# Input and output layouts moved to the host: x, h0, weights, bias and result arrive already arranged by partition, and the on-chip transposes of x and h0 go away

A Trainium2 kernel in raw Bass, reviewed for correctness before it was run.

## The reference

~~~python
import numpy as np
import jax
import jax.numpy as jnp
def _softmax(x, axis=-1):
    return jax.nn.softmax(x, axis=axis)
def _gelu(x):
    return jax.nn.gelu(x, approximate=True)
def _silu(x):
    return jax.nn.silu(x)
def _sigmoid(x):
    return jax.nn.sigmoid(x)
def _layernorm(x, axis=-1, eps=1e-05):
    m = jnp.mean(x, axis=axis, keepdims=True)
    v = jnp.var(x, axis=axis, keepdims=True)
    return (x - m) / jnp.sqrt(v + eps)
def _scatter_add(tgt, idx, src, axis=0):
    return tgt.at[idx].add(src)
def _segment_sum(src, seg, n):
    return jax.ops.segment_sum(src, seg, n)
kernel_name = 'mk_cond_resid_d1_seqx_r2_26c2ff'
def setup_inputs(seed: int=0):
    np.random.seed(seed)
    _w = jnp.asarray
    def _rec_inputs():
        import jax
        import jax.numpy as jnp
        _rk = jax.random.key(seed)
        x = -0.000125 + 0.9999 * jax.random.normal(jax.random.fold_in(_rk, 1), (32, 512, 512), jnp.float32)
        _lenS = 512 - jax.random.randint(jax.random.fold_in(_rk, 7), (32,), 0, max(1, 512 // 4) + 1, jnp.int32)
        _lenS2 = 512 - jax.random.randint(jax.random.fold_in(_rk, 8), (32,), 0, max(1, 512 // 4) + 1, jnp.int32)
        cond_1024 = -0.00493535 + 1.00056 * jax.random.normal(jax.random.fold_in(_rk, 11), (32, 512), jnp.float32)
        return (x, cond_1024)
    x, cond_1024 = _rec_inputs()
    def _L0_cond_setup():
        import jax, jax.numpy as jnp
        import numpy as np
        import math
        N, T, D, H = (64, 256, 512, 512)
        def lstm_forward(x, h0, Wx, Wh, b):
            Hd = h0.shape[1]
            xW = jnp.einsum('ntd,dg->ntg', x, Wx) + b
            c0 = jnp.zeros_like(h0)
            def step(carry, xw_t):
                prev_h, prev_c = carry
                a = xw_t + prev_h @ Wh
                i = jax.nn.sigmoid(a[:, :Hd])
                f = jax.nn.sigmoid(a[:, Hd:2 * Hd])
                o = jax.nn.sigmoid(a[:, 2 * Hd:3 * Hd])
                g = jnp.tanh(a[:, 3 * Hd:])
                next_c = f * prev_c + i * g
                next_h = o * jnp.tanh(next_c)
                return ((next_h, next_c), next_h)
            (_, _), hs = jax.lax.scan(step, (h0, c0), jnp.swapaxes(xW, 0, 1))
            return jnp.swapaxes(hs, 0, 1)
        key = jax.random.key(seed)
        k1, k2, k3, k4 = jax.random.split(key, 4)
        x = jax.random.normal(k1, (N, T, D), dtype=jnp.float32)
        h0 = jax.random.normal(k2, (N, H), dtype=jnp.float32)
        Wx = jax.random.normal(k3, (D, 4 * H), dtype=jnp.float32) / math.sqrt(D)
        Wh = jax.random.normal(k4, (H, 4 * H), dtype=jnp.float32) / math.sqrt(H)
        b = jnp.zeros((4 * H,), dtype=jnp.float32)
        return {'x': x, 'h0': h0, 'Wx': Wx, 'Wh': Wh, 'b': b}
    _L0_cond_all = _L0_cond_setup()
    _L0_cond_in = {k: v for k, v in _L0_cond_all.items() if k in ('Wx', 'Wh', 'b')}
    del _L0_cond_all
    return {'x': x, 'cond_1024': cond_1024, 'L0_cond_Wx': _L0_cond_in['Wx'], 'L0_cond_Wh': _L0_cond_in['Wh'], 'L0_cond_b': _L0_cond_in['b']}
def reference(x, cond_1024, L0_cond_Wx, L0_cond_Wh, L0_cond_b):
    import jax
    import jax.numpy as jnp
    def _L0_cond_ref(x, h0, Wx, Wh, b):
        import jax, jax.numpy as jnp
        import numpy as np
        import math
        N, T, D, H = (64, 256, 512, 512)
        def lstm_forward(x, h0, Wx, Wh, b):
            Hd = h0.shape[1]
            xW = jnp.einsum('ntd,dg->ntg', x, Wx) + b
            c0 = jnp.zeros_like(h0)
            def step(carry, xw_t):
                prev_h, prev_c = carry
                a = xw_t + prev_h @ Wh
                i = jax.nn.sigmoid(a[:, :Hd])
                f = jax.nn.sigmoid(a[:, Hd:2 * Hd])
                o = jax.nn.sigmoid(a[:, 2 * Hd:3 * Hd])
                g = jnp.tanh(a[:, 3 * Hd:])
                next_c = f * prev_c + i * g
                next_h = o * jnp.tanh(next_c)
                return ((next_h, next_c), next_h)
            (_, _), hs = jax.lax.scan(step, (h0, c0), jnp.swapaxes(xW, 0, 1))
            return jnp.swapaxes(hs, 0, 1)
        return lstm_forward(x, h0, Wx, Wh, b)
    x = x + _L0_cond_ref(x, cond_1024, L0_cond_Wx, L0_cond_Wh, L0_cond_b)
    return x
_drawn_inputs = setup_inputs
def setup_inputs(seed=0):
    import zlib
    import numpy as np
    out = dict(_drawn_inputs(seed))
    spreads = {'L0_cond_b': (0.0, 0.1)}
    factors = {}
    for name, (base, spread) in spreads.items():
        noise = np.random.default_rng([zlib.crc32(name.encode()), seed]).standard_normal(out[name].shape)
        drawn = base * np.exp(spread * noise) if base else spread * noise
        out[name] = jnp.asarray(drawn.astype(out[name].dtype))
    for name, factor in factors.items():
        out[name] = (out[name] * factor).astype(out[name].dtype)
    return out
~~~

## The kernel before

This version passed the check below.

Parts that the change does not touch are left out, as marked.

~~~python
from contextlib import ExitStack
import numpy as np
import concourse.bass as bass
from concourse import mybir
F32 = mybir.dt.float32
F32R = mybir.dt.float32r
F16 = mybir.dt.float16
I32 = mybir.dt.int32
ALU = mybir.AluOpType
ACT = mybir.ActivationFunctionType
AX = mybir.AxisListType
def lstm_residual(nc, x, h0, Wx, Wh, bias, out):
    B, T, D = x.shape
    H = h0.shape[1]
    G = 4 * H
    P = 128
    NJ = H // P
    C = P
    NCH = D // P
    L = 32
    ZW = 4 * C
    HW = ZW // 2
    TB = P // B
    NB = T // TB
    NQ = T // 2
    BODY = 2
    NF = 7
    MANT = 23
    EXP_ONE = 127
    TOP_X = 12
    TOP_W = 13
    TOP_H = 14
    H_TOP = 12
    LOW_FIELD = EXP_ONE - 30
    ctx = ExitStack()
    with ctx:
        def sb(name, shape, dt=F32):
            return ctx.enter_context(nc.sbuf_tensor(name, shape, dt))
        def bank(name):
            return ctx.enter_context(nc.psum_tensor(name, [P, 512], F32))
        def sem(name):
            return ctx.enter_context(nc.semaphore(name))
        wx_hi = sb("wx_hi", [P, NF, 2, NJ * HW], F16)
        wx_lo = sb("wx_lo", [P, NF, 2, NJ * HW], F16)
        wh_hi = sb("wh_hi", [P, NCH, G], F16)
        wh_lo = sb("wh_lo", [P, NCH, G], F16)
        wx_raw = sb("wx_raw", [P, NCH, G])
        wh_raw = sb("wh_raw", [P, NCH, G])
        t1 = sb("t1", [P, 2, G // 2])
        t3 = sb("t3", [P, 2, G // 2])
        bias_bc = sb("bias_bc", [P, ZW])
        bias_d = sb("bias_d", [P, HW])
        x_in = sb("x_in", [P, 2, TB, C])
        x_abs = sb("x_abs", [P, TB * C], F16)
        x_T = sb("x_T", [P, NCH, TB, B])
        forms = sb("forms", [P, 2, 16, 2 * B])
        x0_T = forms[:, 1, 8:16].rearrange("p (ch t) s -> p ch (t s)", ch=NCH).rearrange("p ch (t b) -> p ch t b", b=B)
        x_hi = sb("x_hi", [P, 2, 8, 2 * B], F16)
        x_lo = sb("x_lo", [P, 2, 8, 2 * B], F16)
        p5 = sb("p5", [P, HW])
        x_res = sb("x_res", [P, 2, TB, C])
        y = sb("y", [P, 2, TB, C])
        h0_in = sb("h0_in", [P, C])
        h_T = sb("h_T", [P, NCH, B])
        act = sb("act", [P, ZW])
        gc = sb("gc", [P, 2, 2, C // 2])
        igfc = sb("igfc", [P, 2, 2, C // 2])
        tanh_c = sb("tanh_c", [P, C])
        h32 = sb("h32", [P, C])
        h_hi = sb("h_hi", [P, C], F16)
        h_lo = sb("h_lo", [P, C], F16)
        hT_hi = sb("hT_hi", [P, NCH, B], F16)
        hT_lo = sb("hT_lo", [P, NCH, B], F16)
        wsum = sb("wsum", [P, 2, NCH])
        wmax = sb("wmax", [P, 2])
        wmax_all = sb("wmax_all", [P, 2])
# ... lines 77 to 92 left out
        Z = [bank(f"Z{s}") for s in range(TB)]
# ... lines 94 to 115 left out
        wmax_done = sem("wmax_done")
        wmax_shared = sem("wmax_shared")
        wfield_done = sem("wfield_done")
        wfield_c_done = sem("wfield_c_done")
        w_scale_done = sem("w_scale_done")
        tables_done = sem("tables_done")
        h_turned = sem("h_turned")
        zeros_set = sem("zeros_set")
        c_cleared = sem("c_cleared")
        bias_d_done = sem("bias_d_done")
        xmax_done = sem("xmax_done")
        xmax_seen = sem("xmax_seen")
        xmax_shared = sem("xmax_shared")
        xfield_done = sem("xfield_done")
        xfield_n_done = sem("xfield_n_done")
        zs_done = sem("zs_done")
        scales_done = sem("scales_done")
        scales_seen = sem("scales_seen")
        h_scale_set = sem("h_scale_set")
        z_unscale_set = sem("z_unscale_set")
        x_turned = sem("x_turned")
        x_scaled = sem("x_scaled")
        s1_done = sem("s1_done")
        s2_done = sem("s2_done")
        s3_done = sem("s3_done")
        s4_done = sem("s4_done")
        x_hi_cut = sem("x_hi_cut")
        x_lo_cut = sem("x_lo_cut")
        banks_opened = sem("banks_opened")
        bias_placed = sem("bias_placed")
        raw_done = sem("raw_done")
        z_scaled = sem("z_scaled")
        run_set = sem("run_set")
# ... lines 149 to 164 left out
        h_hi_done = sem("h_hi_done")
        hT_hi_done = sem("hT_hi_done")
        h32_done = sem("h32_done")
        h_lo_done = sem("h_lo_done")
        hT_lo_done = sem("hT_lo_done")
        y_done = sem("y_done")
        x_view = x.rearrange("b t (j c) -> j b t c", j=NJ)
        out_view = out.rearrange("b t (j c) -> j b t c", j=NJ)
        wx_view = Wx.rearrange("(j ch l) g -> ch j l g", j=NJ, ch=NCH)
        wh_view = Wh.rearrange("(j ch l) g -> ch j l g", j=NJ, ch=NCH)
        bias_view = bias.rearrange("(g j c) -> j g c", g=4, j=NJ)
        h0_view = h0.rearrange("b (j c) -> j b c", j=NJ)
        HC = C // 2
        HG = G // 2
        W_ORDER = ((0, "B11"), (1, "B21"), (4, "T1"), (5, "T2"), (6, "T3"), (2, "B22"), (3, "T4"))
        W_NAMED = {name: k for k, name in W_ORDER}
        CUT = {(k, cp): cp * NF + place for cp in range(2) for place, (k, _) in enumerate(W_ORDER)}
        WX_ARRIVE = (0, 2, 1, 3)
        WX_NTH = {ch: n + 1 for n, ch in enumerate(WX_ARRIVE)}
        def half(tile, a):
            return tile[:, a * HC:(a + 1) * HC]
        def half_gates(tile, a):
            return tile.rearrange("p (g a c) -> p a g c", g=4, a=2)[:, a]
        def by_tile(w):
            return w.rearrange("p (g j c) -> p j g c", g=4, j=NJ)
        def half_by_tile(w):
            return w.rearrange("p (g j c) -> p j g c", g=2, j=NJ)
# ... lines 192 to 197 left out
        def forms_of_pair(r, e):
            return forms[:, r].rearrange("p (k e) s -> p e k s", e=2)[:, e]
        def x_scale(r, cp):
            return scales[:, r, cp:cp + 1].bitcast(F32)
        def z_scale(r):
            return scales[:, r, 3:4].bitcast(F32)
        def row_scale(cp):
            return w_scale[:, cp:cp + 1].bitcast(F32)
        def wh_scale():
            return w_scale[:, 2:3].bitcast(F32)
        FIRST_PAIR = TB // 2
        def nth(q):
            return q - (FIRST_PAIR - 1)
        def taken(q):
            return (not isinstance(q, int) or q >= FIRST_PAIR) and within(q, NQ)
        def load_weights(engine, raw, view, loaded, chunks, tiles):
            for ch in chunks:
                for j in tiles:
                    engine.dma_start(raw[L * j:L * j + L, ch], view[ch, j]).then_inc(loaded[ch], 16)
        TURNS = (0, 2, 1, 3)
        def started(value):
            return not isinstance(value, int) or value > 0
        def first(n):
            return isinstance(n, int) and n == 0
        def within(value, end):
            return not isinstance(value, int) or value < end
        def run_blocks(engine, block):
            def body(i):
                for r in range(BODY):
                    block(i, i * BODY + r, r)
            last = NB // BODY
            body(0)
            with engine.Fori(1, last - 3) as i:
                body(i)
            for i in range(last - 3, last):
                body(i)
        block_ctx = ctx.enter_context(nc.Block())
        @block_ctx.sync
        def _(sp):
            def load_x(n, r):
                for j in range(NJ):
                    sp.dma_start(x_in[L * j:L * j + B, r], x_view[j, :, bass.ds(n * TB, TB), :]).then_inc(x_loaded[r], 16)
            def load_res(n, r):
                for j in range(NJ):
                    sp.dma_start(x_res[L * j:L * j + B, r], x_view[j, :, bass.ds(n * TB, TB), :]).then_inc(res_loaded[r], 16)
            load_weights(sp, wx_raw, wx_view, wx_loaded, WX_ARRIVE, TURNS)
            for j in range(NJ):
                sp.dma_start(h0_in[L * j:L * j + B], h0_view[j]).then_inc(h0_loaded, 16)
            load_x(1, 1)
            load_weights(sp, wh_raw, wh_view, wh_loaded, range(NCH), TURNS)
            load_res(0, 0)
            for n in range(3):
                sp.wait_ge(x_turned, n + 1)
                sp.wait_ge(xmax_done, n + 1)
                load_x(n + 2, n % 2)
            def block(i, n, r):
                if within(n + 5, NB):
                    sp.wait_ge(x_turned, n + 4)
                    sp.wait_ge(xmax_done, n + 4)
                    load_x(n + 5, 1 - r)
                if within(n + 1, NB):
                    if started(n):
                        sp.wait_ge(y_done, n * TB)
                    load_res(n + 1, 1 - r)
                if isinstance(n, int) and n == NB - 1:
                    sp.wait_ge(y_done, T - 1)
                    for j in range(NJ):
                        sp.dma_start(out_view[j, :, T - TB:T - 1, :], y[L * j:L * j + B, r, 0:TB - 1]).then_inc(y_stored[r], 16)
                    sp.wait_ge(y_done, T)
                    for j in range(NJ // 2):
                        sp.dma_start(out_view[j, :, T - 1, :], y[L * j:L * j + B, r, TB - 1]).then_inc(y_stored[r], 16)
                else:
                    sp.wait_ge(y_done, n * TB + TB)
                    for j in range(NJ):
                        sp.dma_start(out_view[j, :, bass.ds(n * TB, TB), :], y[L * j:L * j + B, r]).then_inc(y_stored[r], 16)
            run_blocks(sp, block)
            sp.wait_ge(y_stored[0], 16 * NJ * (NB // 2))
            sp.wait_ge(y_stored[1], 16 * NJ * (NB // 2 + 1))
        @block_ctx.tensor
        def _(pe):
            def add(out, lhsT, rhs, last=False):
                return nc.tensor.matmul(out, lhsT, rhs, start=False, stop=last, skip_group_check=True)
            pe.wait_ge(zeros_set, 2)
            for b in Z + run + extra:
                for j in range(NJ):
                    mm = nc.tensor.matmul(b[L * j:L * j + B, :], hT_hi[:, 0, :],
                                          x_lo[:, 0].rearrange("p k s -> p (k s)"), start=True, stop=True)
                mm.then_inc(banks_opened, 1)
            pe.wait_ge(bias_placed, TB)
            pe.wait_ge(x_turned, 1)
            for ch in WX_ARRIVE:
                pe.wait_ge(wx_loaded[ch], 16 * NJ)
                raw = by_tile(wx_raw[:, ch])
                for s in range(TB):
                    for j in range(NJ):
                        mm = add(Z[s][L * j:L * j + B, :], x0_T[:, ch, s, :], raw[:, j])
                mm.then_inc(raw_done, 1)
            pe.wait_ge(h_turned, 1)
            for ch in range(NCH):
                pe.wait_ge(wh_loaded[ch], 16 * NJ)
                raw = by_tile(wh_raw[:, ch])
                for j in range(NJ):
                    mm = add(Z[0][L * j:L * j + B, :], h_T[:, ch, :], raw[:, j], ch == NCH - 1)
            mm.then_inc(z_done, 1)
            def product(k, q, e, b, col, chunks=(0, 1)):
                f, odd = x_form[k]
                for cp in chunks:
                    if isinstance(q, int) and q == FIRST_PAIR:
                        pe.wait_ge(wx_lo_cut, CUT[k, cp] + 1)
                    for xp, wp in ((x_hi, wx_hi), (x_hi, wx_lo), (x_lo, wx_hi)):
                        for j in range(NJ):
                            mm = add(b[L * j:L * j + B, col * HW:(col + 1) * HW], xp[:, e, 2 * f + cp, odd * B:(odd + 1) * B],
                                     half_by_tile(wp[:, k, cp])[:, j])
                return mm
            def first_product(q, e):
                pe.wait_ge(x_lo_cut, nth(q))
                pe.wait_ge(run_set, nth(q))
                product(0, q, e, run[e], 0).then_inc(p1_done, 1)
            def second_products(q, e):
                pe.wait_ge(c11_set, nth(q))
                product(5, q, e, run[e], 0)
                product(1, q, e, Z[2 * e], 0).then_inc(p2_done, 1)
                pe.wait_ge(extra_set, nth(q))
                return product(4, q, e, extra[e], 0, (0,))
            def third_products(q, e):
                pe.wait_ge(c12_set, nth(q))
                product(6, q, e, run[e], 0).then_inc(p7_done, 1)
                product(2, q, e, Z[2 * e], 1)
                return product(4, q, e, extra[e], 0, (1,))
            def last_product(q, e):
                pe.wait_ge(c21_set, nth(q))
                pe.wait_ge(c22_set, nth(q))
                return product(3, q, e, Z[2 * e + 1], 0)
            def recurrent_part(t, s):
                for part, ht in enumerate((hT_hi, hT_lo)):
                    for ch in range(NCH):
                        if part == 0 and ch % 2 == 0:
                            pe.wait_ge(hT_hi_done, 2 * t - 1 + ch // 2)
                        if part == 1 and ch == 0:
                            pe.wait_ge(hT_lo_done, t)
                        if part == 0 and isinstance(t, int) and t == 1:
                            pe.wait_ge(wh_lo_cut, ch + 1)
                        for w in ((wh_hi, wh_lo) if part == 0 else (wh_hi,)):
                            for j in range(NJ):
                                mm = add(Z[s][L * j:L * j + B, :], ht[:, ch, :], by_tile(w[:, ch])[:, j],
                                         part == 1 and ch == NCH - 1)
                mm.then_inc(z_done, 1)
            def block(n):
                for s in range(TB):
                    t = n * TB + s
                    q, e = 2 * n + s // 2, s // 2
                    if started(t):
                        if isinstance(t, int) and t < TB:
                            pe.wait_ge(z_scaled, t)
                        if s % 2 == 0 and taken(q):
                            pe.wait_ge(c12_added, nth(q))
                        recurrent_part(t, s)
                    if s % 2 == 0:
                        if taken(q + 1):
                            mm = third_products(q + 1, 1 - e)
                            mm.then_inc(p5_done, 1)
                        if taken(q + 2):
                            first_product(q + 2, e)
                    else:
                        if taken(q + 2):
                            second_products(q + 2, e)
                        if taken(q + 1):
                            mm = last_product(q + 1, 1 - e)
                            mm.then_inc(slot_done, 1)
            block(0)
            with pe.Fori(1, NB - 2) as n:
                block(n)
            block(NB - 2)
            block(NB - 1)
        @block_ctx.scalar
        def _(sc):
            def sum_of_x(n, r, count):
                sc.wait_ge(x_loaded[r], 16 * NJ * count)
                if started(n):
                    sc.wait_ge(xmax_shared, n)
                nc.scalar.activation(x_abs[:, :], x_in[:, r].rearrange("p t c -> p (t c)"), ACT.Abs,
                                     accum_out=xmax[:, :]).then_inc(xmax_done, 1)
            def scale_x(n, r):
                sc.wait_ge(x_turned, n + 1)
                sc.wait_ge(scales_done, n + 1)
                if started(n - 2):
                    sc.wait_ge(x_lo_cut, nth(2 * n - 3))
                for cp in range(2):
                    nc.scalar.activation(forms[:, r, 0:8].rearrange("p (f cp e) s -> p cp f (e s)", f=2, cp=2)[:, cp],
                                         x_T[:, :, :, :].rearrange("p (f cp) t b -> p cp f (t b)", cp=2)[:, cp], ACT.Copy,
                                         scale=x_scale(r, cp)).then_inc(x_scaled, 1)
            def cut_x_hi(q, n, r, e):
                sc.wait_ge(s4_done, n)
                if started(nth(q - 2)):
                    sc.wait_ge(slot_done, nth(q - 2))
                nc.scalar.activation(x_hi[:, e], forms_of_pair(r, e), ACT.Copy).then_inc(x_hi_cut, 1)
            def set_run(q, e, r):
                if started(nth(q - 2)):
                    sc.wait_ge(c22_set, nth(q - 2))
                nc.scalar.activation(run[e][:, 0:HW], bias_bc[:, 0:HW], ACT.Copy, scale=z_scale(r)).then_inc(run_set, 1)
            def set_extra(q, e, r):
                if started(nth(q - 2)):
                    sc.wait_ge(p5_taken, nth(q - 2))
                nc.scalar.activation(extra[e][:, 0:HW], bias_d[:, :], ACT.Copy, scale=z_scale(r)).then_inc(extra_set, 1)
            def set_c11(q, e):
                sc.wait_ge(p1_done, nth(q))
# ... lines 404 to 420 left out
            def gates(t, s):
                scale = 1.0 if isinstance(t, int) and t == 0 else z_unscale
                for a in range(2):
                    nc.scalar.activation(half_gates(act, a)[:, 0:2], half_gates(Z[s], a)[:, 0:2],
# ... lines 425 to 428 left out
                                     ACT.Sigmoid, scale=scale).then_inc(gates_done, 1)
            def tanh_of_c(t):
                for a in range(2):
                    sc.wait_ge(c_done, 2 * t + 1 + a)
                    nc.scalar.activation(half(tanh_c, a), gc[:, a, 1], ACT.Tanh).then_inc(gates_done, 1)
            for j in range(NJ):
                sc.dma_start(x_in[L * j:L * j + B, 0], x_view[j, :, 0:TB, :]).then_inc(x_loaded[0], 16)
            for j in range(NJ):
                sc.dma_start(bias_bc[L * j:L * j + B].rearrange("p (g c) -> p g c", g=4),
                             bias_view[j].partition_broadcast(B)).then_inc(bias_loaded, 16)
            sc.wait_ge(c_cleared, 1)
            nc.scalar.activation(tanh_c[:, 0:1], gc[:, 0, 1, 0:1], ACT.Sigmoid)
            sc.wait_ge(bias_loaded, 16 * NJ)
            sc.wait_ge(banks_opened, 8)
            for s in range(TB):
                nc.scalar.activation(Z[s][:, :], bias_bc[:, :], ACT.Copy).then_inc(bias_placed, 1)
            sum_of_x(0, 0, 1)
            def cut_wx_hi(cp, *forms_cut):
                for name in forms_cut:
                    k = W_NAMED[name]
                    made = {"T1": t1_made, "T2": t2_made, "T3": t3_made, "T4": t4_made}.get(name)
                    if made is not None:
                        sc.wait_ge(made, cp + 1)
                    nc.scalar.activation(wx_hi[:, k, cp], w_form[k][:, cp], ACT.Copy, scale=row_scale(cp)).then_inc(wx_hi_cut, 1)
            def cut_wh_hi(ch):
                nc.scalar.activation(wh_hi[:, ch], wh_raw[:, ch], ACT.Copy, scale=wh_scale()).then_inc(wh_hi_cut, 1)
            def sum_of_wx(ch):
                sc.wait_ge(wx_loaded[ch], 16 * NJ)
                nc.scalar.activation(wh_hi[:, ch], wx_raw[:, ch], ACT.Abs, accum_out=wsum[:, 0, ch:ch + 1]).then_inc(wx_summed, 1)
            def sum_of_wh(ch):
                sc.wait_ge(wh_loaded[ch], 16 * NJ)
                nc.scalar.activation(wh_lo[:, ch], wh_raw[:, ch], ACT.Abs, accum_out=wsum[:, 1, ch:ch + 1]).then_inc(wh_summed, 1)
            def scale_raw(s):
                sc.wait_ge(raw_done, NCH)
                sc.wait_ge(scales_done, 1)
                nc.scalar.activation(Z[s][:, :], Z[s][:, :], ACT.Copy, scale=z_scale(0)).then_inc(z_scaled, 1)
            sum_of_wx(0)
            sum_of_wx(2)
# ... lines 467 to 498 left out
            sum_of_x(2, 0, 2)
            def block(i, n, r):
                for s in range(TB):
                    if not first(n) or s > 0:
                        sc.wait_ge(z_done, n * TB + s + 1)
                        gates(n * TB + s, s)
                        tanh_of_c(n * TB + s)
# ... lines 506 to 531 left out
                    if s == 3:
                        if within(2 * n + 4, NQ):
                            cut_x_hi(2 * n + 4, n + 2, r, 0)
                        if within(2 * n + 3, NQ):
                            set_c12(2 * n + 3, 1)
                        if within(2 * n + 4, NQ):
                            set_run(2 * n + 4, 0, r)
                            set_extra(2 * n + 4, 0, r)
                        if within(n + 1, NB):
                            set_z_unscale(n + 1, 1 - r)
            run_blocks(sc, block)
            sc.wait_ge(y_done, T)
            for j in range(NJ // 2, NJ):
                sc.dma_start(out_view[j, :, T - 1, :], y[L * j:L * j + B, 1, TB - 1]).then_inc(y_stored[1], 16)
        @block_ctx.vector
        def _(v):
            def turn_x(n, r, count):
                v.wait_ge(x_loaded[r], 16 * NJ * count)
                if started(n - 1):
                    v.wait_ge(x_scaled, 2 * (n - 1))
                x_turn = x0_T if isinstance(n, int) and n == 0 else x_T
                nc.vector.transpose(x_turn[:, :, :, :].rearrange("p ch t b -> p t ch b"),
                                    x_in[:, r].rearrange("p t (ch l) -> p t ch l", ch=NCH)).then_inc(x_turned, 1)
            def first_forms(n, r):
                v.wait_ge(x_scaled, 2 * n)
                if isinstance(n, int) and n == 1:
                    v.wait_ge(raw_done, NCH)
                nc.vector.tensor_tensor(form(r, 2, 0), form(r, 0, 1), form(r, 1, 1), ALU.add).then_inc(s1_done, 1)
                nc.vector.tensor_tensor(form(r, 3, 0), form(r, 0, 0), form(r, 0, 1), ALU.subtract).then_inc(s3_done, 1)
            def last_forms(n, r):
                v.wait_ge(s1_done, n)
                nc.vector.tensor_tensor(form(r, 2, 1), form(r, 2, 0), form(r, 0, 0), ALU.subtract).then_inc(s2_done, 1)
                v.wait_ge(s3_done, n)
# ... lines 565 to 569 left out
            def add_extra(q, e):
                v.wait_ge(p5_taken, nth(q))
                v.wait_ge(c12_set, nth(q))
                nc.vector.tensor_tensor(Z[2 * e][:, HW:], Z[2 * e][:, HW:], p5[:, :], ALU.add).then_inc(c12_added, 1)
                v.wait_ge(c21_set, nth(q))
                nc.vector.tensor_tensor(Z[2 * e + 1][:, HW:], run[e][:, 0:HW], p5[:, :], ALU.add).then_inc(c22_set, 1)
            def field_of_sum(n, r):
                v.wait_ge(xmax_shared, n + 1)
# ... lines 578 to 583 left out
            def scale_of_z(n):
                v.wait_ge(xfield_n_done, n + 1)
                nc.vector.tensor_scalar(zs[:, :], xfield_n[:, :], zs_of_x[:, :], zs_of_h[:, :],
                                        ALU.add, ALU.min).then_inc(zs_done, 1)
            def scales_of_block(n, r):
                v.wait_ge(zs_done, n + 1)
                if started(n - 1):
                    v.wait_ge(z_unscale_set, n - 1)
                nc.vector.scalar_tensor_tensor(scales[:, r], scale_mul[:, :], zs[:, :], scale_add[:, :],
                                               ALU.mult, ALU.add).then_inc(scales_done, 1)
            def scale_block(n, r):
                field_of_sum(n, r)
# ... lines 596 to 602 left out
            def scale_of_rows(cp):
# ... lines 604 to 610 left out
                nc.vector.tensor_scalar(w_scale[:, cp:cp + 1], row_field[:, cp:cp + 1], -1.0,
                                        float((2 * EXP_ONE + TOP_W) << MANT), ALU.mult, ALU.add).then_inc(row_scale_done, 1)
            def largest_weight(k):
                v.wait_ge((wx_summed, wh_summed)[k], NCH)
                nc.vector.tensor_reduce(wmax[:, k:k + 1], wsum[:, k], AX.X, ALU.max).then_inc(wmax_done, 1)
            def weight_scale(k):
# ... lines 617 to 621 left out
                nc.vector.tensor_scalar(wfield_c[:, k:k + 1], wfield[:, k:k + 1], float(LOW_FIELD << MANT), None,
                                        ALU.max).then_inc(wfield_c_done, 1)
                v.wait_ge(wfield_c_done, k + 1)
                nc.vector.tensor_scalar(w_scale[:, at:at + 1], wfield_c[:, k:k + 1], -1.0,
                                        float((2 * EXP_ONE + top) << MANT), ALU.mult, ALU.add).then_inc(w_scale_done, 1)
            def make_t1(cp):
                v.wait_ge(wx_loaded[cp], 16 * NJ)
                nc.vector.tensor_tensor(t1[:, cp], w_block(0, 1)[:, cp], w_block(0, 0)[:, cp], ALU.subtract).then_inc(t1_made, 1)
            def make_t3(cp):
                v.wait_ge(wx_loaded[2 + cp], 16 * NJ)
                nc.vector.tensor_tensor(t3[:, cp], w_block(1, 1)[:, cp], w_block(0, 1)[:, cp], ALU.subtract).then_inc(t3_made, 1)
            def make_t2(cp):
                v.wait_ge(raw_done, WX_NTH[cp])
                v.wait_ge(wx_summed, WX_NTH[cp])
                v.wait_ge(t1_made, cp + 1)
                v.wait_ge(t3_made, cp + 1)
                nc.vector.tensor_tensor(w_block(0, 1)[:, cp], t3[:, cp], w_block(0, 0)[:, cp], ALU.add).then_inc(t2_made, 1)
            def make_t4(cp):
                v.wait_ge(raw_done, WX_NTH[2 + cp])
                v.wait_ge(t2_made, cp + 1)
                v.wait_ge(wx_lo_cut, CUT[1, cp] + 1)
# ... lines 643 to 659 left out
            def scale_tables():
                v.wait_ge(w_scale_done, 2)
                nc.vector.tensor_scalar(zs_of_x[:, :], w_scale[:, 3:4], float((EXP_ONE + TOP_X) << MANT), None,
                                        ALU.add).then_inc(tables_done, 1)
                nc.vector.tensor_scalar(zs_of_h[:, :], w_scale[:, 2:3], float(H_TOP << MANT), None,
                                        ALU.add).then_inc(tables_done, 1)
                nc.vector.tensor_scalar(scale_add[:, 0:3], w_scale[:, 0:3], -1.0, float(EXP_ONE << MANT),
                                        ALU.mult, ALU.add).then_inc(tables_done, 1)
                v.wait_ge(tables_done, 7)
            def scales_from_weights():
# ... lines 670 to 673 left out
                set_h_scale(0, 0)
            def prepare():
                nc.vector.memset(hT_hi[:, 0, :], 0.0).then_inc(zeros_set, 1)
                nc.vector.memset(x_lo[:, 0], 0.0).then_inc(zeros_set, 1)
                nc.vector.memset(gc[:, :, 1], 0.0).then_inc(c_cleared, 1)
                constant_tables()
                turn_x(0, 0, 1)
                v.wait_ge(bias_loaded, 16 * NJ)
                nc.vector.tensor_tensor(bias_d[:, :], bias_bc[:, HW:], bias_bc[:, 0:HW], ALU.subtract).then_inc(bias_d_done, 1)
                make_t1(0)
                make_t3(0)
                scale_of_rows(0)
                make_t2(0)
# ... lines 687 to 691 left out
                scale_of_rows(1)
                largest_weight(0)
                make_t2(1)
                cut_wx_lo(0, "B22", "T4")
                cut_wx_lo(1, "B11", "B21")
                make_t4(1)
                v.wait_ge(h0_loaded, 16 * NJ)
                nc.vector.transpose(h_T[:, :, :], h0_in[:, :].rearrange("p (ch l) -> p ch l", ch=NCH)).then_inc(h_turned, 1)
                weight_scale(0)
                turn_x(1, 1, 1)
                cut_wx_lo(1, "T1", "T2", "T3", "B22", "T4")
                largest_weight(1)
                step(0)
                cut_wh_lo(0)
                first_forms(1, 1)
                last_forms(1, 1)
# ... lines 708 to 724 left out
            def first_c(t):
                v.wait_ge(igfc_done, 3 * t + 2)
                nc.vector.tensor_tensor(gc[:, 0, 1], igfc[:, 0, 1], igfc[:, 0, 0], ALU.add).then_inc(c_done, 1)
            def last_products(t):
                v.wait_ge(gates_done, 7 * t + 4)
                nc.vector.tensor_tensor(igfc[:, 1], half_gates(act, 1)[:, 0:2], gc[:, 1], ALU.mult).then_inc(igfc_done, 1)
            def last_c(t):
                v.wait_ge(igfc_done, 3 * t + 3)
                nc.vector.tensor_tensor(gc[:, 1, 1], igfc[:, 1, 1], igfc[:, 1, 0], ALU.add).then_inc(c_done, 1)
            def step(t):
                first_products(t)
# ... lines 736 to 758 left out
                nc.vector.scalar_tensor_tensor(h_lo[:, :], h32[:, :], h_scale[:, :], h_hi[:, :],
                                               ALU.mult, ALU.subtract).then_inc(h_lo_done, 1)
                v.wait_ge(h_lo_done, t + 1)
                nc.vector.transpose(hT_lo[:, :, :], h_lo[:, :].rearrange("p (ch l) -> p ch l", ch=NCH)).then_inc(hT_lo_done, 1)
            def add_x(i, s, r):
                if s == 0:
                    v.wait_ge(res_loaded[r], (i + 1) * (16 * NJ))
                    if started(i):
                        v.wait_ge(y_stored[r], i * (16 * NJ))
                nc.vector.tensor_tensor(y[:, r, s], h32[:, :], x_res[:, r, s], ALU.add).then_inc(y_done, 1)
            def block(i, n, r):
                for s in range(TB):
                    if not first(n) or s > 0:
                        step(n * TB + s)
                    if first(n) and s == 0:
                        turn_x(2, 0, 2)
                        scale_block(2, 0)
                    if s == 3 and within(n + 3, NB):
                        field_of_sum(n + 3, 1 - r)
                    add_x(i, s, r)
                    if s == 3 and within(n + 3, NB):
                        negate_field(n + 3)
                    if s == 0:
                        if taken(2 * n + 1):
                            add_extra(2 * n + 1, 1)
                        if within(n + 2, NB) and not first(n):
                            first_forms(n + 2, r)
                    if s == 1:
                        if first(n):
                            first_forms(n + 2, r)
                        if within(2 * n + 3, NQ):
                            cut_x_lo(2 * n + 3, 1 - r, 1)
                        if within(n + 3, NB):
                            turn_x(n + 3, 1 - r, i + 2 + r)
                    if s == 2:
                        if within(2 * n + 2, NQ):
                            add_extra(2 * n + 2, 0)
                        if within(n + 2, NB):
                            last_forms(n + 2, r)
                        if within(n + 1, NB):
                            set_h_scale(n + 1, 1 - r)
                    if s == 3:
                        if within(n + 3, NB):
                            scale_of_z(n + 3)
                        if within(2 * n + 4, NQ):
                            cut_x_lo(2 * n + 4, r, 0)
                        if within(n + 3, NB):
                            scales_of_block(n + 3, 1 - r)
            prepare()
# ... lines 808 to 810 left out
        def _(pool):
            def share_xmax(n, r):
                pool.wait_ge(xmax_done, n + 1)
                if started(n - 1):
                    pool.wait_ge(scales_done, n - 1)
                pool.sem_inc(xmax_seen, 1)
                nc.gpsimd.partition_all_reduce(xmax_all[:, r:r + 1], xmax[:, :], P, bass.bass_isa.ReduceOp.max).then_inc(xmax_shared, 1)
            share_xmax(0, 0)
            for k in range(2):
                pool.wait_ge(wmax_done, k + 1)
                nc.gpsimd.partition_all_reduce(wmax_all[:, k:k + 1], wmax[:, k:k + 1], P,
                                               bass.bass_isa.ReduceOp.max).then_inc(wmax_shared, 1)
                if k == 0:
                    share_xmax(1, 1)
            share_xmax(2, 0)
            def block(i, n, r):
                if within(n + 3, NB):
                    share_xmax(n + 3, 1 - r)
            run_blocks(pool, block)
def kernel(x, cond_1024, L0_cond_Wx, L0_cond_Wh, L0_cond_b):
    import concourse.bacc as bacc
    from concourse.bass_utils import run_bass_kernel_spmd
    nc = bacc.Bacc("TRN2", target_bir_lowering=False, num_devices=1)
    given = {"x": x, "h0": cond_1024, "Wx": L0_cond_Wx, "Wh": L0_cond_Wh, "bias": L0_cond_b}
    arrays = {f"in_{name}": np.ascontiguousarray(a) for name, a in given.items()}
    ins = [nc.dram_tensor(name, a.shape, mybir.dt.from_np(a.dtype), kind="ExternalInput").ap()
           for name, a in arrays.items()]
    y = nc.dram_tensor("out_y", arrays["in_x"].shape, F32, kind="ExternalOutput").ap()
    lstm_residual(nc, *ins, y)
    return run_bass_kernel_spmd(nc, [arrays], core_ids=[0]).results[0]["out_y"]
~~~

## The change

The host now arranges every DRAM tensor in the order in which the chip holds it, so that each block of x, each weight chunk and each stored block but the last is one 128-partition DMA instead of four 32-partition ones. The Vector engine therefore drops `turn_x` and the transpose of h0. `x_T` becomes a two-slot buffer filled straight by DMA, and the semaphore counts shrink to match one DMA per transfer.

~~~diff
--- before.py
+++ after.py
@@ -8,21 +8,17 @@
 I32 = mybir.dt.int32
 ALU = mybir.AluOpType
 ACT = mybir.ActivationFunctionType
 AX = mybir.AxisListType
-def lstm_residual(nc, x, h0, Wx, Wh, bias, out):
-    B, T, D = x.shape
-    H = h0.shape[1]
-    G = 4 * H
-    P = 128
-    NJ = H // P
-    C = P
-    NCH = D // P
+def lstm_residual(nc, x_rows, x_cols, h0_cols, Wx, Wh, bias, out):
+    NB, P, TB, C = x_rows.shape
+    NCH, _, G = Wx.shape
+    NJ = 4
     L = 32
+    B = P // NJ
+    T = NB * TB
     ZW = 4 * C
     HW = ZW // 2
-    TB = P // B
-    NB = T // TB
     NQ = T // 2
     BODY = 2
     NF = 7
     MANT = 23
@@ -49,19 +45,16 @@
         t1 = sb("t1", [P, 2, G // 2])
         t3 = sb("t3", [P, 2, G // 2])
         bias_bc = sb("bias_bc", [P, ZW])
         bias_d = sb("bias_d", [P, HW])
-        x_in = sb("x_in", [P, 2, TB, C])
         x_abs = sb("x_abs", [P, TB * C], F16)
-        x_T = sb("x_T", [P, NCH, TB, B])
+        x_T = sb("x_T", [P, 2, NCH, TB, B])
         forms = sb("forms", [P, 2, 16, 2 * B])
-        x0_T = forms[:, 1, 8:16].rearrange("p (ch t) s -> p ch (t s)", ch=NCH).rearrange("p ch (t b) -> p ch t b", b=B)
         x_hi = sb("x_hi", [P, 2, 8, 2 * B], F16)
         x_lo = sb("x_lo", [P, 2, 8, 2 * B], F16)
         p5 = sb("p5", [P, HW])
         x_res = sb("x_res", [P, 2, TB, C])
         y = sb("y", [P, 2, TB, C])
-        h0_in = sb("h0_in", [P, C])
         h_T = sb("h_T", [P, NCH, B])
         act = sb("act", [P, ZW])
         gc = sb("gc", [P, 2, 2, C // 2])
         igfc = sb("igfc", [P, 2, 2, C // 2])
@@ -118,9 +111,8 @@
         wfield_done = sem("wfield_done")
         wfield_c_done = sem("wfield_c_done")
         w_scale_done = sem("w_scale_done")
         tables_done = sem("tables_done")
-        h_turned = sem("h_turned")
         zeros_set = sem("zeros_set")
         c_cleared = sem("c_cleared")
         bias_d_done = sem("bias_d_done")
         xmax_done = sem("xmax_done")
@@ -132,9 +124,8 @@
         scales_done = sem("scales_done")
         scales_seen = sem("scales_seen")
         h_scale_set = sem("h_scale_set")
         z_unscale_set = sem("z_unscale_set")
-        x_turned = sem("x_turned")
         x_scaled = sem("x_scaled")
         s1_done = sem("s1_done")
         s2_done = sem("s2_done")
         s3_done = sem("s3_done")
@@ -167,14 +158,9 @@
         h32_done = sem("h32_done")
         h_lo_done = sem("h_lo_done")
         hT_lo_done = sem("hT_lo_done")
         y_done = sem("y_done")
-        x_view = x.rearrange("b t (j c) -> j b t c", j=NJ)
-        out_view = out.rearrange("b t (j c) -> j b t c", j=NJ)
-        wx_view = Wx.rearrange("(j ch l) g -> ch j l g", j=NJ, ch=NCH)
-        wh_view = Wh.rearrange("(j ch l) g -> ch j l g", j=NJ, ch=NCH)
-        bias_view = bias.rearrange("(g j c) -> j g c", g=4, j=NJ)
-        h0_view = h0.rearrange("b (j c) -> j b c", j=NJ)
+        bias_view = bias.rearrange("(j w) -> j w", j=NJ)
         HC = C // 2
         HG = G // 2
         W_ORDER = ((0, "B11"), (1, "B21"), (4, "T1"), (5, "T2"), (6, "T3"), (2, "B22"), (3, "T4"))
         W_NAMED = {name: k for k, name in W_ORDER}
@@ -209,13 +195,13 @@
         def nth(q):
             return q - (FIRST_PAIR - 1)
         def taken(q):
             return (not isinstance(q, int) or q >= FIRST_PAIR) and within(q, NQ)
-        def load_weights(engine, raw, view, loaded, chunks, tiles):
+        def load_weights(engine, raw, given, loaded, chunks):
             for ch in chunks:
-                for j in tiles:
-                    engine.dma_start(raw[L * j:L * j + L, ch], view[ch, j]).then_inc(loaded[ch], 16)
-        TURNS = (0, 2, 1, 3)
+                engine.dma_start(raw[:, ch], given[ch]).then_inc(loaded[ch], 16)
+        def flat(block):
+            return block.rearrange("p t c -> p (t c)")
         def started(value):
             return not isinstance(value, int) or value > 0
         def first(n):
             return isinstance(n, int) and n == 0
@@ -234,46 +220,40 @@
         block_ctx = ctx.enter_context(nc.Block())
         @block_ctx.sync
         def _(sp):
             def load_x(n, r):
-                for j in range(NJ):
-                    sp.dma_start(x_in[L * j:L * j + B, r], x_view[j, :, bass.ds(n * TB, TB), :]).then_inc(x_loaded[r], 16)
+                sp.dma_start(x_T[:, r].rearrange("p ch t b -> p (ch t b)"), x_cols[n]).then_inc(x_loaded[r], 16)
             def load_res(n, r):
-                for j in range(NJ):
-                    sp.dma_start(x_res[L * j:L * j + B, r], x_view[j, :, bass.ds(n * TB, TB), :]).then_inc(res_loaded[r], 16)
-            load_weights(sp, wx_raw, wx_view, wx_loaded, WX_ARRIVE, TURNS)
-            for j in range(NJ):
-                sp.dma_start(h0_in[L * j:L * j + B], h0_view[j]).then_inc(h0_loaded, 16)
+                sp.dma_start(flat(x_res[:, r]), flat(x_rows[n])).then_inc(res_loaded[r], 16)
+            load_weights(sp, wx_raw, Wx, wx_loaded, WX_ARRIVE)
+            sp.dma_start(h_T[:, :, :].rearrange("p ch b -> p (ch b)"), h0_cols).then_inc(h0_loaded, 16)
             load_x(1, 1)
-            load_weights(sp, wh_raw, wh_view, wh_loaded, range(NCH), TURNS)
+            load_weights(sp, wh_raw, Wh, wh_loaded, range(NCH))
             load_res(0, 0)
-            for n in range(3):
-                sp.wait_ge(x_turned, n + 1)
-                sp.wait_ge(xmax_done, n + 1)
-                load_x(n + 2, n % 2)
+            sp.wait_ge(raw_done, NCH)
+            sp.wait_ge(xmax_done, 1)
+            load_x(2, 0)
+            sp.wait_ge(x_scaled, 2)
+            load_x(3, 1)
             def block(i, n, r):
-                if within(n + 5, NB):
-                    sp.wait_ge(x_turned, n + 4)
-                    sp.wait_ge(xmax_done, n + 4)
-                    load_x(n + 5, 1 - r)
+                if within(n + 4, NB):
+                    sp.wait_ge(x_scaled, 2 * (n + 2))
+                    load_x(n + 4, r)
                 if within(n + 1, NB):
                     if started(n):
                         sp.wait_ge(y_done, n * TB)
                     load_res(n + 1, 1 - r)
                 if isinstance(n, int) and n == NB - 1:
                     sp.wait_ge(y_done, T - 1)
-                    for j in range(NJ):
-                        sp.dma_start(out_view[j, :, T - TB:T - 1, :], y[L * j:L * j + B, r, 0:TB - 1]).then_inc(y_stored[r], 16)
+                    sp.dma_start(flat(out[n, :, 0:TB - 1]), flat(y[:, r, 0:TB - 1])).then_inc(y_stored[r], 16)
                     sp.wait_ge(y_done, T)
-                    for j in range(NJ // 2):
-                        sp.dma_start(out_view[j, :, T - 1, :], y[L * j:L * j + B, r, TB - 1]).then_inc(y_stored[r], 16)
+                    sp.dma_start(out[n, 0:P // 2, TB - 1], y[0:P // 2, r, TB - 1]).then_inc(y_stored[r], 16)
                 else:
                     sp.wait_ge(y_done, n * TB + TB)
-                    for j in range(NJ):
-                        sp.dma_start(out_view[j, :, bass.ds(n * TB, TB), :], y[L * j:L * j + B, r]).then_inc(y_stored[r], 16)
+                    sp.dma_start(flat(out[n]), flat(y[:, r])).then_inc(y_stored[r], 16)
             run_blocks(sp, block)
-            sp.wait_ge(y_stored[0], 16 * NJ * (NB // 2))
-            sp.wait_ge(y_stored[1], 16 * NJ * (NB // 2 + 1))
+            sp.wait_ge(y_stored[0], 16 * (NB // 2))
+            sp.wait_ge(y_stored[1], 16 * (NB // 2 + 2))
         @block_ctx.tensor
         def _(pe):
             def add(out, lhsT, rhs, last=False):
                 return nc.tensor.matmul(out, lhsT, rhs, start=False, stop=last, skip_group_check=True)
@@ -283,19 +263,19 @@
                     mm = nc.tensor.matmul(b[L * j:L * j + B, :], hT_hi[:, 0, :],
                                           x_lo[:, 0].rearrange("p k s -> p (k s)"), start=True, stop=True)
                 mm.then_inc(banks_opened, 1)
             pe.wait_ge(bias_placed, TB)
-            pe.wait_ge(x_turned, 1)
+            pe.wait_ge(x_loaded[0], 16)
             for ch in WX_ARRIVE:
-                pe.wait_ge(wx_loaded[ch], 16 * NJ)
+                pe.wait_ge(wx_loaded[ch], 16)
                 raw = by_tile(wx_raw[:, ch])
                 for s in range(TB):
                     for j in range(NJ):
-                        mm = add(Z[s][L * j:L * j + B, :], x0_T[:, ch, s, :], raw[:, j])
+                        mm = add(Z[s][L * j:L * j + B, :], x_T[:, 0, ch, s, :], raw[:, j])
                 mm.then_inc(raw_done, 1)
-            pe.wait_ge(h_turned, 1)
+            pe.wait_ge(h0_loaded, 16)
             for ch in range(NCH):
-                pe.wait_ge(wh_loaded[ch], 16 * NJ)
+                pe.wait_ge(wh_loaded[ch], 16)
                 raw = by_tile(wh_raw[:, ch])
                 for j in range(NJ):
                     mm = add(Z[0][L * j:L * j + B, :], h_T[:, ch, :], raw[:, j], ch == NCH - 1)
             mm.then_inc(z_done, 1)
@@ -371,21 +351,20 @@
             block(NB - 1)
         @block_ctx.scalar
         def _(sc):
             def sum_of_x(n, r, count):
-                sc.wait_ge(x_loaded[r], 16 * NJ * count)
+                sc.wait_ge(x_loaded[r], 16 * count)
                 if started(n):
                     sc.wait_ge(xmax_shared, n)
-                nc.scalar.activation(x_abs[:, :], x_in[:, r].rearrange("p t c -> p (t c)"), ACT.Abs,
+                nc.scalar.activation(x_abs[:, :], x_T[:, r].rearrange("p ch t b -> p (ch t b)"), ACT.Abs,
                                      accum_out=xmax[:, :]).then_inc(xmax_done, 1)
             def scale_x(n, r):
-                sc.wait_ge(x_turned, n + 1)
                 sc.wait_ge(scales_done, n + 1)
                 if started(n - 2):
                     sc.wait_ge(x_lo_cut, nth(2 * n - 3))
                 for cp in range(2):
                     nc.scalar.activation(forms[:, r, 0:8].rearrange("p (f cp e) s -> p cp f (e s)", f=2, cp=2)[:, cp],
-                                         x_T[:, :, :, :].rearrange("p (f cp) t b -> p cp f (t b)", cp=2)[:, cp], ACT.Copy,
+                                         x_T[:, r].rearrange("p (f cp) t b -> p cp f (t b)", cp=2)[:, cp], ACT.Copy,
                                          scale=x_scale(r, cp)).then_inc(x_scaled, 1)
             def cut_x_hi(q, n, r, e):
                 sc.wait_ge(s4_done, n)
                 if started(nth(q - 2)):
@@ -431,12 +410,10 @@
                 for a in range(2):
                     sc.wait_ge(c_done, 2 * t + 1 + a)
                     nc.scalar.activation(half(tanh_c, a), gc[:, a, 1], ACT.Tanh).then_inc(gates_done, 1)
             for j in range(NJ):
-                sc.dma_start(x_in[L * j:L * j + B, 0], x_view[j, :, 0:TB, :]).then_inc(x_loaded[0], 16)
-            for j in range(NJ):
-                sc.dma_start(bias_bc[L * j:L * j + B].rearrange("p (g c) -> p g c", g=4),
-                             bias_view[j].partition_broadcast(B)).then_inc(bias_loaded, 16)
+                sc.dma_start(bias_bc[L * j:L * j + B], bias_view[j].partition_broadcast(B)).then_inc(bias_loaded, 16)
+            sc.dma_start(x_T[:, 0].rearrange("p ch t b -> p (ch t b)"), x_cols[0]).then_inc(x_loaded[0], 16)
             sc.wait_ge(c_cleared, 1)
             nc.scalar.activation(tanh_c[:, 0:1], gc[:, 0, 1, 0:1], ACT.Sigmoid)
             sc.wait_ge(bias_loaded, 16 * NJ)
             sc.wait_ge(banks_opened, 8)
@@ -452,12 +429,12 @@
                     nc.scalar.activation(wx_hi[:, k, cp], w_form[k][:, cp], ACT.Copy, scale=row_scale(cp)).then_inc(wx_hi_cut, 1)
             def cut_wh_hi(ch):
                 nc.scalar.activation(wh_hi[:, ch], wh_raw[:, ch], ACT.Copy, scale=wh_scale()).then_inc(wh_hi_cut, 1)
             def sum_of_wx(ch):
-                sc.wait_ge(wx_loaded[ch], 16 * NJ)
+                sc.wait_ge(wx_loaded[ch], 16)
                 nc.scalar.activation(wh_hi[:, ch], wx_raw[:, ch], ACT.Abs, accum_out=wsum[:, 0, ch:ch + 1]).then_inc(wx_summed, 1)
             def sum_of_wh(ch):
-                sc.wait_ge(wh_loaded[ch], 16 * NJ)
+                sc.wait_ge(wh_loaded[ch], 16)
                 nc.scalar.activation(wh_lo[:, ch], wh_raw[:, ch], ACT.Abs, accum_out=wsum[:, 1, ch:ch + 1]).then_inc(wh_summed, 1)
             def scale_raw(s):
                 sc.wait_ge(raw_done, NCH)
                 sc.wait_ge(scales_done, 1)
@@ -540,23 +517,13 @@
                         if within(n + 1, NB):
                             set_z_unscale(n + 1, 1 - r)
             run_blocks(sc, block)
             sc.wait_ge(y_done, T)
-            for j in range(NJ // 2, NJ):
-                sc.dma_start(out_view[j, :, T - 1, :], y[L * j:L * j + B, 1, TB - 1]).then_inc(y_stored[1], 16)
+            sc.dma_start(out[NB - 1, P // 2:P, TB - 1], y[P // 2:P, 1, TB - 1]).then_inc(y_stored[1], 16)
         @block_ctx.vector
         def _(v):
-            def turn_x(n, r, count):
-                v.wait_ge(x_loaded[r], 16 * NJ * count)
-                if started(n - 1):
-                    v.wait_ge(x_scaled, 2 * (n - 1))
-                x_turn = x0_T if isinstance(n, int) and n == 0 else x_T
-                nc.vector.transpose(x_turn[:, :, :, :].rearrange("p ch t b -> p t ch b"),
-                                    x_in[:, r].rearrange("p t (ch l) -> p t ch l", ch=NCH)).then_inc(x_turned, 1)
             def first_forms(n, r):
                 v.wait_ge(x_scaled, 2 * n)
-                if isinstance(n, int) and n == 1:
-                    v.wait_ge(raw_done, NCH)
                 nc.vector.tensor_tensor(form(r, 2, 0), form(r, 0, 1), form(r, 1, 1), ALU.add).then_inc(s1_done, 1)
                 nc.vector.tensor_tensor(form(r, 3, 0), form(r, 0, 0), form(r, 0, 1), ALU.subtract).then_inc(s3_done, 1)
             def last_forms(n, r):
                 v.wait_ge(s1_done, n)
@@ -624,12 +591,12 @@
                 v.wait_ge(wfield_c_done, k + 1)
                 nc.vector.tensor_scalar(w_scale[:, at:at + 1], wfield_c[:, k:k + 1], -1.0,
                                         float((2 * EXP_ONE + top) << MANT), ALU.mult, ALU.add).then_inc(w_scale_done, 1)
             def make_t1(cp):
-                v.wait_ge(wx_loaded[cp], 16 * NJ)
+                v.wait_ge(wx_loaded[cp], 16)
                 nc.vector.tensor_tensor(t1[:, cp], w_block(0, 1)[:, cp], w_block(0, 0)[:, cp], ALU.subtract).then_inc(t1_made, 1)
             def make_t3(cp):
-                v.wait_ge(wx_loaded[2 + cp], 16 * NJ)
+                v.wait_ge(wx_loaded[2 + cp], 16)
                 nc.vector.tensor_tensor(t3[:, cp], w_block(1, 1)[:, cp], w_block(0, 1)[:, cp], ALU.subtract).then_inc(t3_made, 1)
             def make_t2(cp):
                 v.wait_ge(raw_done, WX_NTH[cp])
                 v.wait_ge(wx_summed, WX_NTH[cp])
@@ -676,9 +643,8 @@
                 nc.vector.memset(hT_hi[:, 0, :], 0.0).then_inc(zeros_set, 1)
                 nc.vector.memset(x_lo[:, 0], 0.0).then_inc(zeros_set, 1)
                 nc.vector.memset(gc[:, :, 1], 0.0).then_inc(c_cleared, 1)
                 constant_tables()
-                turn_x(0, 0, 1)
                 v.wait_ge(bias_loaded, 16 * NJ)
                 nc.vector.tensor_tensor(bias_d[:, :], bias_bc[:, HW:], bias_bc[:, 0:HW], ALU.subtract).then_inc(bias_d_done, 1)
                 make_t1(0)
                 make_t3(0)
@@ -694,12 +660,9 @@
                 make_t2(1)
                 cut_wx_lo(0, "B22", "T4")
                 cut_wx_lo(1, "B11", "B21")
                 make_t4(1)
-                v.wait_ge(h0_loaded, 16 * NJ)
-                nc.vector.transpose(h_T[:, :, :], h0_in[:, :].rearrange("p (ch l) -> p ch l", ch=NCH)).then_inc(h_turned, 1)
                 weight_scale(0)
-                turn_x(1, 1, 1)
                 cut_wx_lo(1, "T1", "T2", "T3", "B22", "T4")
                 largest_weight(1)
                 step(0)
                 cut_wh_lo(0)
@@ -761,18 +724,17 @@
                 v.wait_ge(h_lo_done, t + 1)
                 nc.vector.transpose(hT_lo[:, :, :], h_lo[:, :].rearrange("p (ch l) -> p ch l", ch=NCH)).then_inc(hT_lo_done, 1)
             def add_x(i, s, r):
                 if s == 0:
-                    v.wait_ge(res_loaded[r], (i + 1) * (16 * NJ))
+                    v.wait_ge(res_loaded[r], (i + 1) * 16)
                     if started(i):
-                        v.wait_ge(y_stored[r], i * (16 * NJ))
+                        v.wait_ge(y_stored[r], i * 16)
                 nc.vector.tensor_tensor(y[:, r, s], h32[:, :], x_res[:, r, s], ALU.add).then_inc(y_done, 1)
             def block(i, n, r):
                 for s in range(TB):
                     if not first(n) or s > 0:
                         step(n * TB + s)
                     if first(n) and s == 0:
-                        turn_x(2, 0, 2)
                         scale_block(2, 0)
                     if s == 3 and within(n + 3, NB):
                         field_of_sum(n + 3, 1 - r)
                     add_x(i, s, r)
@@ -787,10 +749,8 @@
                         if first(n):
                             first_forms(n + 2, r)
                         if within(2 * n + 3, NQ):
                             cut_x_lo(2 * n + 3, 1 - r, 1)
-                        if within(n + 3, NB):
-                            turn_x(n + 3, 1 - r, i + 2 + r)
                     if s == 2:
                         if within(2 * n + 2, NQ):
                             add_extra(2 * n + 2, 0)
                         if within(n + 2, NB):
@@ -830,11 +790,25 @@
 def kernel(x, cond_1024, L0_cond_Wx, L0_cond_Wh, L0_cond_b):
     import concourse.bacc as bacc
     from concourse.bass_utils import run_bass_kernel_spmd
     nc = bacc.Bacc("TRN2", target_bir_lowering=False, num_devices=1)
-    given = {"x": x, "h0": cond_1024, "Wx": L0_cond_Wx, "Wh": L0_cond_Wh, "bias": L0_cond_b}
+    x, h0, Wx, Wh, bias = (np.asarray(a) for a in (x, cond_1024, L0_cond_Wx, L0_cond_Wh, L0_cond_b))
+    B, T, D = x.shape
+    J, CH, L = 4, 4, 32
+    TB = 128 // B
+    NB = T // TB
+    x6 = x.reshape(B, NB, TB, J, CH, L)
+    given = {
+        "x_rows": x6.transpose(1, 3, 0, 2, 4, 5).reshape(NB, J * B, TB, CH * L),
+        "x_cols": x6.transpose(1, 3, 5, 4, 2, 0).reshape(NB, J * L, CH * TB * B),
+        "h0_cols": h0.reshape(B, J, CH, L).transpose(1, 3, 2, 0).reshape(J * L, CH * B),
+        "Wx": Wx.reshape(J, CH, L, -1).transpose(1, 0, 2, 3).reshape(CH, J * L, -1),
+        "Wh": Wh.reshape(J, CH, L, -1).transpose(1, 0, 2, 3).reshape(CH, J * L, -1),
+        "bias": bias.reshape(4, J, CH * L).transpose(1, 0, 2).reshape(-1),
+    }
     arrays = {f"in_{name}": np.ascontiguousarray(a) for name, a in given.items()}
     ins = [nc.dram_tensor(name, a.shape, mybir.dt.from_np(a.dtype), kind="ExternalInput").ap()
            for name, a in arrays.items()]
-    y = nc.dram_tensor("out_y", arrays["in_x"].shape, F32, kind="ExternalOutput").ap()
+    y = nc.dram_tensor("out_y", arrays["in_x_rows"].shape, F32, kind="ExternalOutput").ap()
     lstm_residual(nc, *ins, y)
-    return run_bass_kernel_spmd(nc, [arrays], core_ids=[0]).results[0]["out_y"]
+    rows = run_bass_kernel_spmd(nc, [arrays], core_ids=[0]).results[0]["out_y"]
+    return np.asarray(rows).reshape(NB, J, B, TB, CH * L).transpose(2, 0, 3, 1, 4).reshape(B, T, D)
~~~

## The check

The check is the build for the chip, then a run in the instruction-level simulator with its race detector on. The run must end, and the outputs must be finite and agree with the reference within bounds. The ways it can end:

A. it passes
B. a data race: two accesses to the same memory (SBUF, PSUM or DRAM) that nothing orders, a PSUM bank conflict among them
C. a semaphore race: a wait that different increments can meet, or an increment or clear that is not ordered with a wait and can change what the wait sees
D. deadlock or hang: instructions wait on each other for ever, whether the build finds the cycle, the simulator stops, or the run times out
E. NaN or inf turns up in an output or on the way
F. wrong values: finite, but they differ from the reference by more than the check allows
G. a read of memory that was never written or still holds another tile's data, or an access out of bounds
H. the build refuses the kernel: no space, an operand or instruction that the hardware rules do not allow, or a check of the builder such as low-precision accumulation
I. the chip stops the program with an error

## The review, before the run

**x_T slots, the largest change.** Slot 0 first holds block 0. It is written by the ScalarE-queue DMA and read by the raw matmuls (`x_T[:, 0, ch, s, :]`) and by `sum_of_x(0, 0, 1)`. Both readers wait for `x_loaded[0]` at 16. Its next writer, `load_x(2, 0)`, sits behind `sp.wait_ge(raw_done, NCH)` and `sp.wait_ge(xmax_done, 1)`, so both readers are done.

Slot 1 is refilled by `load_x(3, 1)` after `x_scaled` reaches 2, which is both halves of `scale_x(1, 1)`. In the loop, `load_x(n + 4, r)` waits for `2 * (n + 2)`, the end of `scale_x(n + 2, r)`, the last reader of that slot. The matching `sum_of_x` is earlier, because `scale_x` waits on `scales_done`, which descends from `xmax_shared` and `xmax_done`.

**Dropped `x_turned` wait in `scale_x`.** The DMA is still ordered before the read, since `sum_of_x` waits on `x_loaded` on the same engine. The `forms` reuse is still held by `x_lo_cut, nth(2 * n - 3)`.

**Dropped `raw_done` wait in `first_forms`.** It protected `x0_T`, which lived inside `forms[:, 1, 8:16]`. That alias is gone.

**Dropped `h_turned`.** PE now waits for `h0_loaded` at 16, and a single DMA writes `h_T`. PE may reach the h0 product earlier, but it writes only `Z[0]`, which ScalarE does not touch again until `z_done`.

**Progress.** `sum_of_x(n + 3)` in block n needs the load issued in SP block n-1, which needs `scale_x(n + 1)` from ScalarE block n-1. Block 0 needs load 3, which needs only `scale_x(1)`. SP block 0 waits for `x_scaled` at 4, which needs only loads already issued. `load_res(n + 1)` now follows the x_scaled wait, but it is first needed in block n+1. Loads end at n = 123 with block 127, so all 128 are issued.

**Counts.**
- `x_loaded`: block 2i+3 is the (i+2)th load of slot 1 and block 2i+4 is the (i+3)th of slot 0. The removed `turn_x` used `i + 2 + r`, which matches. Only one load per slot is in flight.
- `res_loaded`: `(i + 1) * 16`, one DMA per block. The refill waits for `y_done` at `n * TB`.
- `y_stored[0]`: 64 stores. `y_stored[1]`: 63 whole blocks plus three pieces of the last block make 66, equal to `NB // 2 + 2`.
- `wx_loaded` and `wh_loaded`: one DMA per chunk, and every shown wait is 16. `bias_loaded` keeps four DMAs and `16 * NJ`.

**Layouts.** The 32×32 block transpose gave `x_T[32j+l, ch, t, b] = x[b, t, 128j+32ch+l]`. The host transpose `(1, 3, 5, 4, 2, 0)` gives (nb, j, l, ch, t, b), the same. Weights land at partition 32j+l of chunk ch, as before. Bias becomes (j, g, c), matching `bias_bc`. h0 becomes (j, l, ch, b). `x_rows` is (nb, j·b, t, c), and the final `transpose(2, 0, 3, 1, 4)` inverts it. Argument order matches the dictionary order.

**Numerics.** The |x| sum now runs over (ch, t, b) in one partition instead of (t, c). The maximum over partitions still bounds every element. The Winograd forms combine distinct (f, odd) entries of one x_T partition, so they are bounded too. Sums stay near 410 to 460, in the same binade, so the scales barely move.

**Space and shapes.** `x_in` and `h0_in` free more bytes than `x_T` gains. The `flat` merges, including the three-step slice, are contiguous.

**Least trust:** direct indexing with a loop expression (`x_cols[n]`, `x_rows[n]`, `out[n]`) where the old code used `bass.ds`. It should give a dynamic offset as the slice did. After that come the unseen lines, which would have to hold no old name or 64-count wait.

Chances: A 86%, B 3%, C 1%, D 3%, E 0.5%, F 2%, G 0.5%, H 3.5%, I 0.5%.

Forecast: A.

## The result

The version passed the check. It also gave the right result on a Trainium2 chip.

## Why

The change keeps every hand-over and mostly replaces one semaphore by another that implies at least as much.

**`x_T` as a two-slot DMA target.** Before, `x_in` took the DMA and `x_T` was a Vector product. Now the DMA writes what ScalarE and PE read, so a refill must wait for the last reader.
- Block 0 in slot 0 has two readers, the raw matmuls and `sum_of_x(0, 0, 1)`. `load_x(2, 0)` stands behind `sp.wait_ge(raw_done, NCH)` and `sp.wait_ge(xmax_done, 1)`. Dropping the `raw_done` wait would let block 2 land under matmuls that still read block 0.
- Later blocks are read last by `scale_x`. Block 0 is never scaled, so `x_scaled` stands at 2m after block m. `sp.wait_ge(x_scaled, 2 * (n + 2))` is thus the end of block n+2, the tenant of slot r, and `load_x(n + 4, r)` takes that slot. Keeping the old `load_x(n + 5, 1 - r)` with this wait could overwrite block n+3 before it was scaled (not run).
- `sum_of_x` is also finished by then: `scale_x` waits for `scales_done`, which follows `xmax_shared`, and the pool waits for `xmax_done` first.

**Reads without `x_turned`.** `sum_of_x` waits for `x_loaded[r]` on ScalarE itself before `scale_x` reads the same slot. PE has its own `pe.wait_ge(x_loaded[0], 16)`. The count cannot be met by another transfer, because the next load of slot 0 is behind `raw_done`.

**The removed `raw_done` wait in `first_forms`.** It guarded `x0_T`, a view of `forms[:, 1, 8:16]`. The view went in the same change, so nothing in `forms` is read by the raw matmuls any more. The wait was also implied already: `make_t4(1)`, earlier in `prepare` on the same engine, waits for `raw_done` at `WX_NTH[3]`, which is 4, the same count as `NCH`.

**Counts.** Each load except the bias is now one DMA worth 16.
- A wait left at `16 * NJ` on `wx_loaded`, `wh_loaded` or `h0_loaded` would ask for 64 where only 16 ever comes, which is a hang (not run). `bias_loaded` rightly keeps 64, since its loop over `NJ` stays.
- With NB = 128, `y_stored[1]` gets 63 whole blocks and three pieces of the last, 66 in all, which is `NB // 2 + 2`. Keeping `NB // 2 + 1` would let SP leave one piece early.
- `sum_of_x` holds the factor 16 inside itself, so its callers need no edit.

**Progress.** SP now waits for `x_scaled` before `load_res(n + 1)` and the store of block n. From n = 2 on, scaling block n+2 needs scales made on Vector in block n-1, whose residual was loaded in SP block n-2; for n = 0 and 1 the scales come from Vector block 0, whose residual is loaded before the loop. In the printed lines no wait points forward.

**Layouts.** The 32×32 block transpose gave `x_T[32j+l, ch, t, b] = x[b, t, 128j+32ch+l]`. `x6.transpose(1, 3, 5, 4, 2, 0)` gives (nb, j, l, ch, t, b), which is the same. Swapping t and b would give finite, wrong values. The last `transpose(2, 0, 3, 1, 4)` inverts `x_rows`.

**Numerics.** The sum of |x| now runs over (ch, t, b), but the forms combine entries of one `x_T` partition, and the maximum over partitions still bounds them.

**Not settled.** No failed earlier try and no run with a part left out is shown, so the slips above are read from the code. The placement of `scale_x` and `sum_of_x` in ScalarE's block is not printed. Nothing shown tells how much time the change saves.

## On a chip

A simulator pass leaves open the order in which DMAs finish on silicon; the Trainium skill's page "DMA: Bandwidth & Descriptors" says only the full semaphore increment means that all data has landed. The code waits for full counts, with one load in flight per `x_T` slot, and the reported chip result was right. Nothing shown tells how often or at what speed it ran there.

## The review in hindsight

The forecast was right. The step that decided it was tracing each `x_T` slot to its last reader: "`load_x(n + 4, r)` waits for `2 * (n + 2)`, the end of `scale_x(n + 2, r)`, the last reader of that slot." Tying the lost wait in `first_forms` to the vanished `x0_T` view accounted for another removal, though the review did not note that `make_t4(1)` already waits for the same `raw_done` count, and the count of 66 for `y_stored[1]` closed the tail.

One real weakness is in the progress paragraph. It states where ScalarE runs `sum_of_x(n + 3)` and `scale_x(n + 1)` as if read, but those calls stand in lines that are left out. The Vector waits, `first_forms(n + 2, r)` and `field_of_sum(n + 3, 1 - r)`, only bound them. It also names `load_res` behind the new wait but not the store of block n, which moved behind it too.

The place it trusted least, indexing such as `x_cols[n]` with a loop expression, built and gave the right values.

## What to carry to other kernels

When a staging buffer and the engine step after it are removed and DMA fills the operand directly, list the last readers of the operand and check that the refill waits for all of them, with the slot and the lead recomputed. When several DMAs become one, recount every wait on that semaphore, the split transfers at the end included. For a removed wait, check whether the memory it guarded is still shared, looking for the view or alias it served, and if it is, whether another wait still gives the same order. Check a host-side transpose by writing out one element's index on both sides.
